# A change to a kernel

A Trainium2 kernel in raw Bass. Each change is traced through the code before it is run; then its result is given, and at the end why.

## The inputs

From the reference program:

~~~python
kernel_name = 'mk_conv_preact_d2_conv_nchw384_r2_940166'
~~~

The reference program's inputs, by name, type and shape:

~~~text
x: float32 [32, 192, 56, 56]
L0_conv_weight: float32 [192, 1, 31, 31]
L0_conv_bias_term: float32 [192]
L1_conv_weight_coord: float32 [1, 4, 2]
L1_conv_radius: float32 [1, 4, 1, 1]
L1_conv_weights: float32 [1, 192, 4]
~~~

## The kernel

This version passes the check below. Parts that the changes do not touch are left out, as marked.

~~~python
from contextlib import ExitStack
import concourse.bass as bass
from concourse import mybir
ALU = mybir.AluOpType
ACT = mybir.ActivationFunctionType
AX_X = mybir.AxisListType.X
F32 = mybir.dt.float32
F32R = mybir.dt.float32r
P = 128
B, C, H, W = 32, 192, 56, 56
GROUPS = 32
CG = C // GROUPS
BANDS = 4
HB = 16
HB_LAST = H - (BANDS - 1) * HB
RUN = HB * W
HALF = RUN // 2
HALVES = H * W // HALF
M = 2 * H
JW = W // 2
N = JW * B
BANK = 512
JH = JW // 2
WP = W + 2
JE = JH + 1
N_X = 2 * JE * B
N_OP = N_X + JE * B
CP = 96
CT = C // CP
K1, K2 = 31, 11
POINTS = 4
EPS = 1e-5
X_RING = 4
H_RING = 3
P_RING = 2
T_RING = 2
AHEAD = 2
FIRST, SECOND = 1, 2
PATTERN = ([(FIRST, 0), (FIRST, 1)] + [x for c in range(CG - 2) for x in ((SECOND, c), (FIRST, c + 2))]
           + [(SECOND, CG - 2), (SECOND, CG - 1)])
SLOTS = len(PATTERN)
FIRST_SLOTS = [s for s in range(SLOTS) if PATTERN[s][0] == FIRST]
SECOND_SLOTS = [s for s in range(SLOTS) if PATTERN[s][0] == SECOND]
NORM_STEPS = 24
class Filter:
    def __init__(self, K, first_pair):
        self.K = K
        self.pad = K // 2
        self.first_pair = first_pair
        self.offset = -1 - 2 * first_pair
        self.d0 = -((self.pad + self.offset + 1) // 2)
        self.D = (self.pad - self.offset + 1) // 2 - self.d0 + 1
        assert self.d0 % 2 == 0 and self.D % 2 == 0
        self.ms = range(self.d0 // 2, self.d0 // 2 + self.D // 2)
# ... lines 55 to 64 left out
        self.padded = self.L * self.period + self.margin * self.cell
    def taps(self, parity_in, parity_out):
        rest = parity_in - parity_out + self.offset + self.pad
        column = rest % 2
        return column, (column - rest) // 2 - self.d0, len(range(column, self.K, 2))
    def products(self):
        even, odd = (0, JE), (JE, JH)
        x0, x1 = (even, odd) if self.first_pair == 0 else (odd, even)
        return [
            (x0[0], 0, x0[1], JH + 1, [(m, 2 * m - self.d0) for m in self.ms]),
            (x1[0], self.first_pair, x1[1], JH, [(m, 2 * m + 1 - self.d0) for m in self.ms]),
            (2 * JE, -1, JE, JH, [(m, self.D + m - self.ms[0]) for m in self.ms]),
        ]
def slots(i):
    if isinstance(i, int) and i == 0:
        return FIRST_SLOTS
    if isinstance(i, int) and i == GROUPS:
        return SECOND_SLOTS
    return list(range(SLOTS))
def job(i, s):
    if isinstance(i, int) and i == 0:
        return FIRST_SLOTS.index(s)
    if isinstance(i, int) and i == GROUPS:
        return SLOTS * i - CG + SECOND_SLOTS.index(s)
    return i * SLOTS + (s - CG)
def channel(i, s):
    conv, c = PATTERN[s]
    return conv, (i if conv == FIRST else i - 1), c
def ring(i, s, size):
    return job(i if isinstance(i, int) else 1, s) % size
def later(i, s, k):
    here = slots(i)
    at = here.index(s) + k
    if at < len(here):
        return i, here[at]
    if isinstance(i, int) and i == GROUPS:
        return None
    return i + 1, slots(i + 1)[at - len(here)]
# ... lines 103 to 109 left out
MEASURED = {0: [0], 1: [1], 3: [2, 3], 5: [4, 5]}
NORM1_SLOT = FIRST_SLOTS[-1]
def norm2_slot(i):
    if isinstance(i, int) and i in (0, GROUPS):
        return None
    if isinstance(i, int) and i == GROUPS - 1:
        return SLOTS - AHEAD
    return SLOTS - 1
def norm2_ordinal(i):
    return 2 * GROUPS - 1 if isinstance(i, int) and i == GROUPS - 1 else i * 2 + 2
def positive(value):
    return not isinstance(value, int) or value > 0
def conv_norm_kernel(nc, x, weight1, bias, coord, radius, weight2, out):
    f1, f2 = Filter(K1, -1), Filter(K2, 0)
    with ExitStack() as ctx:
        def sb(name, shape, dt=F32):
            return ctx.enter_context(nc.sbuf_tensor(name, shape, dt))
        def sem(name):
            return ctx.enter_context(nc.semaphore(name))
        raw = sb("raw", [P, X_RING, CG * RUN])
        scratch = sb("scratch", [P, HB * WP])
        xt = sb("xt", [P, B + N_X])
        xs = sb("xs", [P, JE * B])
        x_hi = sb("x_hi", [P, H_RING, N_OP], F32R)
        x_lo = sb("x_lo", [P, H_RING, N_OP], F32R)
        p0 = sb("p0", [P, (JH + 1) * B])
        p1 = sb("p1", [P, JH * B])
        yt = sb("yt", [P, N])
        toep1 = sb("toep1", [P, T_RING, f1.block], F32R)
        toep2 = sb("toep2", [P, T_RING, f2.block], F32R)
        bias_all = sb("bias_all", [P, C])
        part1 = sb("part1", [P, 2, CG, 6])
        part2 = sb("part2", [P, 2, CG, 6])
        norm1 = sb("norm1", [P, 2])
        norm2 = sb("norm2", [P, 2])
# ... lines 145 to 147 left out
        small = sb("small", [B, 8])
# ... lines 149 to 157 left out
        acc = ctx.enter_context(nc.psum_tensor("acc", [P, P_RING, 3, BANK], F32))
        padded1 = nc.dram_tensor("padded1", [C, 2, f1.padded], F32)
        padded2 = nc.dram_tensor("padded2", [C, 2, f2.padded], F32)
        x_landed = sem("x_landed")
# ... lines 162 to 165 left out
        bufs_zeroed = sem("bufs_zeroed")
        area_zeroed = sem("area_zeroed")
        acc_zeroed = sem("acc_zeroed")
        last_band_zeroed = sem("last_band_zeroed")
        toep_zeroed = sem("toep_zeroed")
# ... lines 171 to 175 left out
        parts1_ready = sem("parts1_ready")
        parts2_ready = sem("parts2_ready")
        norm_chain = sem("norm_chain")
        var_ready = sem("var_ready")
        std_ready = sem("std_ready")
        xn_ready = sem("xn_ready")
        xt_ready = sem("xt_ready")
        xs_ready = sem("xs_ready")
        hi_ready = sem("hi_ready")
        lo_ready = sem("lo_ready")
        lo_sums_ready = sem("lo_sums_ready")
        conv_done = sem("conv_done")
        p01_done = sem("p01_done")
        p01_copied = sem("p01_copied")
        even_ready = sem("even_ready")
        odd_rest_ready = sem("odd_rest_ready")
        odd_ready = sem("odd_ready")
        y_ready = sem("y_ready")
        residual_added = sem("residual_added")
# ... lines 195 to 215 left out
        STAGES = [[(f1, 0, 0)], [(f1, 1, 0)], [(f2, 0, 0), (f2, 1, 2)]]
        LAID = [2 * sum(len(x) for x in STAGES[:k + 1]) for k in range(len(STAGES))]
        STORED = [2 + x for x in LAID]
        def x0_x1(tile):
            return tile.rearrange("p (j s b) -> p s j b", s=2, b=B)
        def apart(tile):
            return tile[:, 0:N_X].rearrange("p (s j b) -> p s j b", s=2, b=B)
        padded_image = scratch[:].rearrange("p (h w) -> p h w", w=WP)
        image = padded_image[:, :, 1:1 + W]
        def raw_rows(g, c):
            return raw_channel(g, c).rearrange("p (h w) -> p h w", w=W)
        def raw_channel(g, c):
            return raw[:, g % X_RING, c * RUN:(c + 1) * RUN]
        def band_rows(q):
            return HB if q < BANDS - 1 else HB_LAST
# ... lines 231 to 235 left out
        def blocks(tile):
            return tile.rearrange("p h (j e) -> p j h e", e=2)
# ... lines 238 to 299 left out
            def iteration(i):
                first = isinstance(i, int) and i == 0
                for s in slots(i):
                    n = job(i, s)
                    if positive(n):
                        sp.wait_ge(conv_done, n)
                        next_toeplitz(*earlier(i, s))
                    if first:
                        filters_and_first_loads(n)
                    if s == 1 and not (isinstance(i, int) and i < 2):
                        sp.wait_ge(residual_added, job(i, 0))
                        store(i - 2, CG // 2, CG)
                    if s == 4 and not (isinstance(i, int) and i + 2 >= GROUPS):
                        if positive(i - 1):
                            sp.wait_ge(out_stored, (i - 1) * (16 * BANDS * 2))
                        sp.wait_ge(x_landed, (i + 2) * (16 * BANDS))
                        load_x(i + 2)
                    if s == SECOND_SLOTS[CG // 2 - 1] + 2 and not first:
                        sp.wait_ge(residual_added, job(i, s - 2) + 1)
                        store(i - 1, 0, CG // 2)
# ... lines 320 to 332 left out
        def _(pool):
            def zero_last_band(g0, g1):
                missing = raw[B * (BANDS - 1):P, g0:g1].rearrange("p g (c n) -> p (g c) n", n=RUN)[:, :, HALF:RUN]
                nc.gpsimd.memset(missing, 0.0).then_inc(last_band_zeroed, 1)
            nc.gpsimd.memset(area[:, area_size // 2:], 0.0).then_inc(area_zeroed, 1)
            pool.wait_ge(area_zeroed, 1)
            nc.gpsimd.memset(toep1[:].bitcast(F32), 0.0).then_inc(toep_zeroed, 1)
            nc.gpsimd.memset(toep2[:].bitcast(F32), 0.0).then_inc(toep_zeroed, 1)
            pool.wait_ge(toep_zeroed, 2)
            zero_last_band(0, 1)
            pool.wait_ge(last_band_zeroed, 1)
            zero_last_band(1, X_RING)
            pool.wait_ge(last_band_zeroed, 2)
            def combine(i, s):
                n = job(i, s)
                pool.wait_ge(p01_copied, n * 2 + 2)
                if positive(n):
                    pool.wait_ge(y_ready, n)
                nc.gpsimd.tensor_tensor(x0_x1(yt[:])[:, 0], p0[:, 0:JH * B].rearrange("p (j b) -> p j b", b=B),
                                        p1[:].rearrange("p (j b) -> p j b", b=B), ALU.add).then_inc(even_ready, 1)
                pool.wait_ge(even_ready, n + 1)
                nc.gpsimd.tensor_tensor(p1[:], p0[:, B:(JH + 1) * B], p1[:], ALU.add).then_inc(odd_rest_ready, 1)
            def add_pairs(i, s):
                n = job(i, s)
                pool.wait_ge(xt_ready, n + 1)
                if positive(n):
                    pool.wait_ge(lo_sums_ready, n)
                start = B if PATTERN[s][0] == FIRST else 0
                pairs = x0_x1(xt[:, start:start + N_X])
                nc.gpsimd.tensor_tensor(xs[:].rearrange("p (j b) -> p j b", b=B), pairs[:, 0], pairs[:, 1], ALU.add
                                        ).then_inc(xs_ready, 1)
            def low_sums(i, s):
                n = job(i, s)
                h = ring(i, s, H_RING)
                pool.wait_ge(hi_ready, n * 2 + 2)
                nc.gpsimd.tensor_tensor(x_lo[:, h, N_X:N_OP], xs[:], x_hi[:, h, N_X:N_OP].bitcast(F32), ALU.subtract
                                        ).then_inc(lo_sums_ready, 1)
            for s in slots(0)[:AHEAD]:
                add_pairs(0, s)
                low_sums(0, s)
            def iteration(i):
                for s in slots(i):
                    combine(i, s)
                    after = later(i, s, AHEAD)
                    if after:
                        add_pairs(*after)
                        low_sums(*after)
            iteration(0)
            with pool.Fori(1, GROUPS - 1) as i:
                iteration(i)
            iteration(GROUPS - 1)
            iteration(GROUPS)
        @block.scalar
        def _(act):
            def high_part(i, s):
                n = job(i, s)
                act.wait_ge(xt_ready, n + 1)
                if positive(n - (H_RING - 1)):
                    act.wait_ge(conv_done, n - (H_RING - 1))
                h = ring(i, s, H_RING)
                nc.scalar.activation(apart(x_hi[:, h, :]), x0_x1(xt[:, B:B + N_X]), ACT.Copy).then_inc(hi_ready, 1)
                act.wait_ge(xs_ready, n + 1)
                nc.scalar.activation(x_hi[:, h, N_X:N_OP], xs[:], ACT.Copy).then_inc(hi_ready, 1)
            def copy_products(i, s):
                n = job(i, s)
                act.wait_ge(p01_done, n + 1)
                if positive(n):
                    act.wait_ge(odd_ready, n)
                acc_n = acc[:, ring(i, s, P_RING)]
                nc.scalar.activation(p0[:], acc_n[:, 0, 0:(JH + 1) * B], ACT.Copy).then_inc(p01_copied, 1)
                nc.scalar.activation(p1[:], acc_n[:, 1, 0:JH * B], ACT.Copy).then_inc(p01_copied, 1)
            def root(f):
                act.wait_ge(var_ready, f + 1)
                nc.scalar.activation(small[:, 5:6], small[:, 4:5], ACT.Sqrt).then_inc(std_ready, 1)
            def filters_high(k):
                done = LAID[k] - 2 * len(STAGES[k])
                if k > 0:
                    act.wait_ge(padded_stored, 16 * STORED[k - 1])
                else:
                    act.wait_ge(area_zeroed, 1)
                for f, t, place in STAGES[k]:
                    for e in range(2):
                        done += 1
                        act.wait_ge(taps_laid, done)
                        dst = padded_rows(f, place + e, 0).bitcast(F32R)
                        nc.scalar.activation(dst[:, :, :, 0:f.D], work(f, e), ACT.Copy).then_inc(w_hi_ready, 1)
                        nc.scalar.activation(dst[:, :, :, f.D:f.L], work_sums(f), ACT.Copy).then_inc(w_hi_ready, 1)
            filters_high(0)
            root(0)
            for s in slots(0)[:AHEAD]:
                high_part(0, s)
            def iteration(i):
                peeled = isinstance(i, int)
                for s in slots(i):
                    copy_products(i, s)
                    if s == NORM1_SLOT and not (peeled and (i == 0 or i >= GROUPS - 1)):
                        root(i * 2 + 1)
                    if s == norm2_slot(i):
                        root(norm2_ordinal(i))
                    after = later(i, s, AHEAD)
                    if after:
                        high_part(*after)
                    if peeled and i == 0:
                        k = job(i, s)
                        if k == CG - 1 - AHEAD:
                            root(1)
                        if k in (0, 2):
                            filters_high(k // 2 + 1)
                        if k == CG - 1:
                            root(2)
# ... lines 443 to 448 left out
        def _(dve):
            def normalisation(f, g, parts, parts_ready, norm):
                done = [0]
                def link(ins):
                    done[0] += 1
                    ins.then_inc(norm_chain, 1)
                def settle():
                    dve.wait_ge(norm_chain, f * NORM_STEPS + done[0])
                dve.wait_ge(parts_ready, (g + 1) * (2 * CG))
                nc.vector.memset(small[:, 1:2], 0.0)
                link(nc.vector.bn_aggr(agg[:, 0, :], parts[:, 0].rearrange("p c k -> p (c k)")))
# ... lines 460 to 490 left out
                for q in range(BANDS):
                    link(nc.vector.tensor_copy(norm[B * q:B * q + B, :], small[:, 6:8]))
                settle()
                assert done[0] == NORM_STEPS
            def statistics(parts, parts_ready, g, c):
                for k in range(2):
                    held = P if k == 0 else B * (BANDS - 1)
                    nc.vector.bn_stats(parts[0:held, k, c, :], raw_channel(g, c)[0:held, k * HALF:(k + 1) * HALF]
                                       ).then_inc(parts_ready, 1)
            def prepare(i, s):
                n = job(i, s)
                conv, g, c = channel(i, s)
                norm = norm1 if conv == FIRST else norm2
                if positive(n):
                    dve.wait_ge(xt_ready, n)
                if positive(n - AHEAD):
                    dve.wait_ge(residual_added, n - AHEAD)
                nc.vector.tensor_scalar(image, raw_rows(g, c), norm[:, 0:1], norm[:, 1:2],
                                        ALU.subtract, ALU.mult).then_inc(xn_ready, 1)
                dve.wait_ge(xn_ready, n + 1)
                if positive(n):
                    dve.wait_ge(lo_ready, n)
                    dve.wait_ge(xs_ready, n)
                nc.vector.transpose(xt[:, B:B + (JW + 1) * B].rearrange("p (j b) -> p j b", b=B),
                                    blocks(padded_image)[:, :, ::-1, :]).then_inc(xt_ready, 1)
            def low_part(i, s):
                n = job(i, s)
                h = ring(i, s, H_RING)
                dve.wait_ge(hi_ready, n * 2 + 1)
                nc.vector.tensor_tensor(apart(x_lo[:, h, :]), x0_x1(xt[:, B:B + N_X]),
                                        apart(x_hi[:, h, :].bitcast(F32)), ALU.subtract).then_inc(lo_ready, 1)
            def bring_back(i, s, prepared):
                n = job(i, s)
                dve.wait_ge(conv_done, n + 1)
                dve.wait_ge(odd_rest_ready, n + 1)
                nc.vector.tensor_tensor(x0_x1(yt[:])[:, 1],
                                        acc[:, ring(i, s, P_RING), 2, 0:JH * B].rearrange("p (j b) -> p j b", b=B),
                                        p1[:].rearrange("p (j b) -> p j b", b=B), ALU.subtract).then_inc(odd_ready, 1)
                dve.wait_ge(odd_ready, n + 1)
                dve.wait_ge(xt_ready, prepared)
                if positive(n):
                    dve.wait_ge(residual_added, n)
                nc.vector.transpose(blocks(image), yt[:].rearrange("p (j b) -> p j b", b=B)).then_inc(y_ready, 1)
            def add_residual(i, s):
                n = job(i, s)
                conv, g, c = channel(i, s)
                dve.wait_ge(y_ready, n + 1)
                if conv == FIRST:
                    nc.vector.scalar_tensor_tensor(raw_rows(g, c), image, bias_all[:, bass.ds(g * CG + c, 1)],
                                                   raw_rows(g, c), ALU.add, ALU.add).then_inc(residual_added, 1)
                else:
                    nc.vector.tensor_tensor(raw_rows(g, c), image, raw_rows(g, c), ALU.add
                                            ).then_inc(residual_added, 1)
            nc.vector.memset(area[:, 0:area_size // 2], 0.0).then_inc(bufs_zeroed, 1)
            nc.vector.memset(spare[:, work_start:work_start + 2 * work_size], 0.0).then_inc(bufs_zeroed, 1)
            nc.vector.memset(xt[:, 0:B], 0.0).then_inc(bufs_zeroed, 1)
            nc.vector.memset(xt[:, N_X:], 0.0).then_inc(bufs_zeroed, 1)
            nc.vector.memset(padded_image[:, :, ::WP - 1], 0.0).then_inc(bufs_zeroed, 1)
            dve.wait_ge(bufs_zeroed, 5)
            steps = [0]
            def step(ins):
                steps[0] += 1
                ins.then_inc(taps_chain, 1)
                dve.wait_ge(taps_chain, steps[0])
            def taps_11x11():
                for k in range(K2):
# ... lines 557 to 605 left out
            filters_low(0)
            nc.vector.memset(acc[B * (BANDS - 1):P], 0.0).then_inc(acc_zeroed, 1)
            dve.wait_ge(x_landed, 16 * BANDS)
            for c in range(CG):
                statistics(part1, parts1_ready, 0, c)
            normalisation(0, 0, part1, parts1_ready, norm1)
            dve.wait_ge(last_band_zeroed, 1)
            for s in slots(0)[:AHEAD]:
                prepare(0, s)
                low_part(0, s)
            taps_11x11()
            def iteration(i):
                peeled = isinstance(i, int)
                for s in slots(i):
                    conv, g, c = channel(i, s)
                    after = later(i, s, AHEAD)
                    measure_next = not (peeled and (i == 0 or i >= GROUPS - 1))
                    if s == 0 and measure_next:
                        dve.wait_ge(x_landed, (i + 2) * (16 * BANDS))
                    if s == norm2_slot(i):
                        normalisation(norm2_ordinal(i), i, part2, parts2_ready, norm2)
                    if after:
                        prepare(*after)
                    if measure_next:
                        for c1 in MEASURED.get(s, []):
                            statistics(part1, parts1_ready, i + 1, c1)
                        if s == NORM1_SLOT:
                            normalisation(i * 2 + 1, i + 1, part1, parts1_ready, norm1)
                    n = job(i, s)
                    bring_back(i, s, min(n + 1 + AHEAD, SLOTS * GROUPS) if isinstance(n, int) else n + (1 + AHEAD))
                    if after:
                        low_part(*after)
                    add_residual(i, s)
                    if conv == FIRST:
                        dve.wait_ge(residual_added, job(i, s) + 1)
                        nc.vector.memset(wait_carrier[:], 0.0)
                        statistics(part2, parts2_ready, i, c)
                    if peeled and n == CG - 1 - AHEAD:
                        dve.wait_ge(last_band_zeroed, 2)
                        dve.wait_ge(x_landed, 16 * BANDS * 2)
                        for c1 in range(CG):
                            statistics(part1, parts1_ready, 1, c1)
                        normalisation(1, 1, part1, parts1_ready, norm1)
                    if peeled and n in (0, 2):
                        filters_low(n // 2 + 1)
                if peeled and i == 0:
                    normalisation(2, 0, part2, parts2_ready, norm2)
# ... lines 653 to 658 left out
        def _(pe):
            pe.wait_ge(acc_zeroed, 1)
            def toeplitz(toep, f, place, part, k):
                return bass.AP(toep, place * f.block + k * f.slab + part, [[T_RING * f.block, P], [2, M]])
            def convolve(i, s, f, toep, place):
                h, p = ring(i, s, H_RING), ring(i, s, P_RING)
                for bank, (start, j_in, n_in, n_out, matrices) in enumerate(f.products()):
                    if bank == 2:
                        pe.wait_ge(lo_sums_ready, job(i, s) + 1)
                    matrices = sorted(matrices, key=lambda x: abs(x[0]))
                    for m, k in matrices:
                        j0, j1 = max(0, j_in - m), min(n_out, j_in + n_in - m)
                        dst = acc[0:M, p, bank, j0 * B:j1 * B]
                        cols = slice((start + j0 + m - j_in) * B, (start + j1 + m - j_in) * B)
                        for part, src in ((0, x_hi), (0, x_lo), (1, x_hi)):
                            last = nc.tensor.matmul(dst, toeplitz(toep, f, place, part, k), src[:, h, cols],
                                                    start=(m == 0 and part == 0 and src is x_hi),
                                                    stop=(m == matrices[-1][0] and part == 1), skip_group_check=True)
                    if bank == 1:
                        last.then_inc(p01_done, 1)
                return last
            def iteration(i):
                for s in slots(i):
                    n = job(i, s)
                    pe.wait_ge(lo_ready, n + 1)
                    if positive(n + 1 - P_RING):
                        pe.wait_ge(odd_ready, n + 1 - P_RING)
                    conv, g, c = channel(i, s)
                    f, toep, landed = (f1, toep1, toep1_landed) if conv == FIRST else (f2, toep2, toep2_landed)
                    pe.wait_ge(landed[c % T_RING], g * (16 * 2 * BANDS * CG // T_RING) + 16 * 2 * BANDS * (c // T_RING + 1))
                    last = convolve(i, s, f, toep, c % T_RING)
                    last.then_inc(conv_done, 1)
            iteration(0)
            with pe.Fori(1, GROUPS - 1) as i:
                iteration(i)
            iteration(GROUPS - 1)
            iteration(GROUPS)
_INS = ["x", "L0_conv_weight", "L0_conv_bias_term", "L1_conv_weight_coord", "L1_conv_radius", "L1_conv_weights"]
def kernel(**inputs):
# ... lines 698 to 702 left out
    for name in _INS:
        a = _np.ascontiguousarray(inputs[name])
        arrays[f"in_{name}_dram"] = a
        args.append(nc.dram_tensor(f"in_{name}_dram", a.shape, mybir.dt.from_np(a.dtype), kind="ExternalInput").ap())
    out = nc.dram_tensor("out_0_dram", (B, C, H, W), F32, kind="ExternalOutput").ap()
# ... lines 708 to 711 left out
~~~

## The check

Each version is built for the chip and then run in the instruction-level simulator with its race detector on. The run must end, and the outputs must be finite and agree with the reference within bounds. A version can fail by a data race, a semaphore race, a deadlock, NaN or inf, wrong values, a read of memory that it has not written, or a refusal by the build. The simulator fills memory that was never written with NaN and refuses most reads of bytes that still belong to an earlier tile.

## Change 1, to the kernel above

~~~diff
--- before.py
+++ after.py
@@ -23,8 +23,9 @@
 JH = JW // 2
 WP = W + 2
 JE = JH + 1
-N_X = 2 * JE * B
-N_OP = N_X + JE * B
+N_D = JE * B
+N_T = (2 * JE + 1) * B
+N_OP = 3 * N_D
 CP = 96
 CT = C // CP
 K1, K2 = 31, 11
@@ -34,6 +35,7 @@
 H_RING = 3
 P_RING = 2
 T_RING = 2
+I_RING = 2
 AHEAD = 2
 FIRST, SECOND = 1, 2
 PATTERN = ([(FIRST, 0), (FIRST, 1)] + [x for c in range(CG - 2) for x in ((SECOND, c), (FIRST, c + 2))]
@@ -41,7 +43,7 @@
 SLOTS = len(PATTERN)
 FIRST_SLOTS = [s for s in range(SLOTS) if PATTERN[s][0] == FIRST]
 SECOND_SLOTS = [s for s in range(SLOTS) if PATTERN[s][0] == SECOND]
-NORM_STEPS = 24
+NORM_STEPS = 25
 class Filter:
     def __init__(self, K, first_pair):
         self.K = K
@@ -68,12 +70,15 @@
         column = rest % 2
         return column, (column - rest) // 2 - self.d0, len(range(column, self.K, 2))
     def products(self):
-        even, odd = (0, JE), (JE, JH)
-        x0, x1 = (even, odd) if self.first_pair == 0 else (odd, even)
+        if self.first_pair == 0:
+            b, d1, d3 = (-1, JH), (-1, JE), (0, JE)
+        else:
+            b, d1, d3 = (-3, JE), (-3, JE), (-3, JE)
+        taps = range(self.D // 2)
         return [
-            (x0[0], 0, x0[1], JH + 1, [(m, 2 * m - self.d0) for m in self.ms]),
-            (x1[0], self.first_pair, x1[1], JH, [(m, 2 * m + 1 - self.d0) for m in self.ms]),
-            (2 * JE, -1, JE, JH, [(m, self.D + m - self.ms[0]) for m in self.ms]),
+            (0, *b, [(m, self.D + m) for m in taps]),
+            (JE, *d1, [(m, 2 * m) for m in taps]),
+            (2 * JE, *d3, [(m, 2 * m + 1) for m in taps]),
         ]
 def slots(i):
     if isinstance(i, int) and i == 0:
@@ -108,13 +113,17 @@
         return None
     return i - 1, slots(i - 1)[-1]
 MEASURED = {0: [0], 1: [1], 3: [2, 3], 5: [4, 5]}
-NORM1_SLOT = FIRST_SLOTS[-1]
-def norm2_slot(i):
-    if isinstance(i, int) and i in (0, GROUPS):
-        return None
-    if isinstance(i, int) and i == GROUPS - 1:
-        return SLOTS - AHEAD
-    return SLOTS - 1
+NORM1_SLOT = 7
+NORM2_SLOT = 10
+LAST_FIRST = FIRST_SLOTS[-1]
+def early_norm2(i):
+    return isinstance(i, int) and i in (0, GROUPS - 1)
+def late_norm2(i):
+    return not (isinstance(i, int) and i in (0, GROUPS - 1, GROUPS))
+def norm_ordinal(conv, g):
+    if conv == FIRST:
+        return 0 if isinstance(g, int) and g == 0 else g * 2 - 1
+    return norm2_ordinal(g)
 def norm2_ordinal(i):
     return 2 * GROUPS - 1 if isinstance(i, int) and i == GROUPS - 1 else i * 2 + 2
 def positive(value):
@@ -127,13 +136,12 @@
         def sem(name):
             return ctx.enter_context(nc.semaphore(name))
         raw = sb("raw", [P, X_RING, CG * RUN])
-        scratch = sb("scratch", [P, HB * WP])
-        xt = sb("xt", [P, B + N_X])
-        xs = sb("xs", [P, JE * B])
+        images = sb("images", [P, I_RING, HB * WP])
+        xt = sb("xt", [P, N_T])
+        xd = sb("xd", [P, 2 * N_D])
         x_hi = sb("x_hi", [P, H_RING, N_OP], F32R)
         x_lo = sb("x_lo", [P, H_RING, N_OP], F32R)
-        p0 = sb("p0", [P, (JH + 1) * B])
-        p1 = sb("p1", [P, JH * B])
+        p2 = sb("p2", [P, JH * B])
         yt = sb("yt", [P, N])
         toep1 = sb("toep1", [P, T_RING, f1.block], F32R)
         toep2 = sb("toep2", [P, T_RING, f2.block], F32R)
@@ -156,6 +164,7 @@
         hat = sb("hat", [CP, K2 * K2])
         taps2 = sb("taps2", [CP, CT, K2 * K2])
         acc = ctx.enter_context(nc.psum_tensor("acc", [P, P_RING, 3, BANK], F32))
+        y_image = ctx.enter_context(nc.psum_tensor("y_image", [P, 2 * BANK], F32))
         padded1 = nc.dram_tensor("padded1", [C, 2, f1.padded], F32)
         padded2 = nc.dram_tensor("padded2", [C, 2, f2.padded], F32)
         x_landed = sem("x_landed")
@@ -180,17 +189,18 @@
         std_ready = sem("std_ready")
         xn_ready = sem("xn_ready")
         xt_ready = sem("xt_ready")
-        xs_ready = sem("xs_ready")
-        hi_ready = sem("hi_ready")
-        lo_ready = sem("lo_ready")
-        lo_sums_ready = sem("lo_sums_ready")
+        xd_ready = sem("xd_ready")
+        hi_b_ready = sem("hi_b_ready")
+        hi_d_ready = sem("hi_d_ready")
+        lo_b_ready = sem("lo_b_ready")
+        lo_d_ready = sem("lo_d_ready")
+        p2_done = sem("p2_done")
+        p1_done = sem("p1_done")
         conv_done = sem("conv_done")
-        p01_done = sem("p01_done")
-        p01_copied = sem("p01_copied")
+        p2_copied = sem("p2_copied")
         even_ready = sem("even_ready")
-        odd_rest_ready = sem("odd_rest_ready")
         odd_ready = sem("odd_ready")
-        y_ready = sem("y_ready")
+        image_ready = sem("image_ready")
         residual_added = sem("residual_added")
         out_stored = sem("out_stored")
         x_dram = x.rearrange("b (g c) h w -> b g c (h w)", c=CG)
@@ -218,10 +228,18 @@
         STORED = [2 + x for x in LAID]
         def x0_x1(tile):
             return tile.rearrange("p (j s b) -> p s j b", s=2, b=B)
-        def apart(tile):
-            return tile[:, 0:N_X].rearrange("p (s j b) -> p s j b", s=2, b=B)
-        padded_image = scratch[:].rearrange("p (h w) -> p h w", w=WP)
-        image = padded_image[:, :, 1:1 + W]
+        def pairs(tile):
+            return tile.rearrange("p (j b) -> p j b", b=B)
+        def image(k):
+            return images[:, k, :].rearrange("p (h w) -> p h w", w=WP)
+        def even_pairs(first, count):
+            return xt[:, 2 * first * B:(2 * first + 2 * count - 1) * B].rearrange(
+                "p (j b) -> p j b", b=B)[:, ::2]
+        def odd_pairs(first, count):
+            return xt[:, (2 * first + 1) * B:(2 * first + 2 * count) * B].rearrange(
+                "p (j b) -> p j b", b=B)[:, ::2]
+        def middle(s):
+            return (odd_pairs(0, JE), JE) if PATTERN[s][0] == FIRST else (even_pairs(1, JH), JH)
         def raw_rows(g, c):
             return raw_channel(g, c).rearrange("p (h w) -> p h w", w=W)
         def raw_channel(g, c):
@@ -343,40 +361,25 @@
             pool.wait_ge(last_band_zeroed, 1)
             zero_last_band(1, X_RING)
             pool.wait_ge(last_band_zeroed, 2)
-            def combine(i, s):
-                n = job(i, s)
-                pool.wait_ge(p01_copied, n * 2 + 2)
-                if positive(n):
-                    pool.wait_ge(y_ready, n)
-                nc.gpsimd.tensor_tensor(x0_x1(yt[:])[:, 0], p0[:, 0:JH * B].rearrange("p (j b) -> p j b", b=B),
-                                        p1[:].rearrange("p (j b) -> p j b", b=B), ALU.add).then_inc(even_ready, 1)
-                pool.wait_ge(even_ready, n + 1)
-                nc.gpsimd.tensor_tensor(p1[:], p0[:, B:(JH + 1) * B], p1[:], ALU.add).then_inc(odd_rest_ready, 1)
-            def add_pairs(i, s):
+            def differences(i, s):
                 n = job(i, s)
                 pool.wait_ge(xt_ready, n + 1)
                 if positive(n):
-                    pool.wait_ge(lo_sums_ready, n)
-                start = B if PATTERN[s][0] == FIRST else 0
-                pairs = x0_x1(xt[:, start:start + N_X])
-                nc.gpsimd.tensor_tensor(xs[:].rearrange("p (j b) -> p j b", b=B), pairs[:, 0], pairs[:, 1], ALU.add
-                                        ).then_inc(xs_ready, 1)
-            def low_sums(i, s):
-                n = job(i, s)
-                h = ring(i, s, H_RING)
-                pool.wait_ge(hi_ready, n * 2 + 2)
-                nc.gpsimd.tensor_tensor(x_lo[:, h, N_X:N_OP], xs[:], x_hi[:, h, N_X:N_OP].bitcast(F32), ALU.subtract
-                                        ).then_inc(lo_sums_ready, 1)
+                    pool.wait_ge(lo_d_ready, n)
+                d1, d3 = pairs(xd[:, 0:N_D]), pairs(xd[:, N_D:2 * N_D])
+                if PATTERN[s][0] == FIRST:
+                    nc.gpsimd.tensor_tensor(d1, even_pairs(0, JE), odd_pairs(0, JE), ALU.subtract).then_inc(xd_ready, 1)
+                    nc.gpsimd.tensor_tensor(d3, even_pairs(1, JE), odd_pairs(0, JE), ALU.subtract).then_inc(xd_ready, 1)
+                else:
+                    nc.gpsimd.tensor_tensor(d1, odd_pairs(0, JE), even_pairs(1, JE), ALU.subtract).then_inc(xd_ready, 1)
+                    nc.gpsimd.tensor_tensor(d3, odd_pairs(0, JE), even_pairs(0, JE), ALU.subtract).then_inc(xd_ready, 1)
             for s in slots(0)[:AHEAD]:
-                add_pairs(0, s)
-                low_sums(0, s)
+                differences(0, s)
             def iteration(i):
                 for s in slots(i):
-                    combine(i, s)
                     after = later(i, s, AHEAD)
                     if after:
-                        add_pairs(*after)
-                        low_sums(*after)
+                        differences(*after)
             iteration(0)
             with pool.Fori(1, GROUPS - 1) as i:
                 iteration(i)
@@ -384,23 +387,34 @@
             iteration(GROUPS)
         @block.scalar
         def _(act):
-            def high_part(i, s):
+            def normalise(i, s):
+                n = job(i, s)
+                conv, g, c = channel(i, s)
+                norm = norm1 if conv == FIRST else norm2
+                if c == 0:
+                    act.wait_ge(norm_chain, (norm_ordinal(conv, g) + 1) * NORM_STEPS)
+                if positive(n - 1):
+                    act.wait_ge(xt_ready, n - 1)
+                nc.scalar.activation(image(ring(i, s, I_RING))[:, :, 1:1 + W], raw_rows(g, c), ACT.Identity,
+                                     bias=norm[:, 0:1], scale=norm[:, 1:2]).then_inc(xn_ready, 1)
+            def high_b(i, s):
                 n = job(i, s)
                 act.wait_ge(xt_ready, n + 1)
                 if positive(n - (H_RING - 1)):
                     act.wait_ge(conv_done, n - (H_RING - 1))
-                h = ring(i, s, H_RING)
-                nc.scalar.activation(apart(x_hi[:, h, :]), x0_x1(xt[:, B:B + N_X]), ACT.Copy).then_inc(hi_ready, 1)
-                act.wait_ge(xs_ready, n + 1)
-                nc.scalar.activation(x_hi[:, h, N_X:N_OP], xs[:], ACT.Copy).then_inc(hi_ready, 1)
-            def copy_products(i, s):
-                n = job(i, s)
-                act.wait_ge(p01_done, n + 1)
+                source, held = middle(s)
+                nc.scalar.activation(pairs(x_hi[:, ring(i, s, H_RING), 0:held * B]), source, ACT.Copy
+                                     ).then_inc(hi_b_ready, 1)
+            def high_d(i, s):
+                n = job(i, s)
+                act.wait_ge(xd_ready, n * 2 + 2)
+                nc.scalar.activation(x_hi[:, ring(i, s, H_RING), N_D:N_OP], xd[:], ACT.Copy).then_inc(hi_d_ready, 1)
+            def copy_p2(i, s):
+                n = job(i, s)
+                act.wait_ge(p2_done, n + 1)
                 if positive(n):
                     act.wait_ge(odd_ready, n)
-                acc_n = acc[:, ring(i, s, P_RING)]
-                nc.scalar.activation(p0[:], acc_n[:, 0, 0:(JH + 1) * B], ACT.Copy).then_inc(p01_copied, 1)
-                nc.scalar.activation(p1[:], acc_n[:, 1, 0:JH * B], ACT.Copy).then_inc(p01_copied, 1)
+                nc.scalar.activation(p2[:], acc[:, ring(i, s, P_RING), 0, 0:JH * B], ACT.Copy).then_inc(p2_copied, 1)
             def root(f):
                 act.wait_ge(var_ready, f + 1)
                 nc.scalar.activation(small[:, 5:6], small[:, 4:5], ACT.Sqrt).then_inc(std_ready, 1)
@@ -420,26 +434,31 @@
             filters_high(0)
             root(0)
             for s in slots(0)[:AHEAD]:
-                high_part(0, s)
+                normalise(0, s)
+                high_b(0, s)
+                high_d(0, s)
+            normalise(*later(0, 0, AHEAD))
             def iteration(i):
                 peeled = isinstance(i, int)
                 for s in slots(i):
-                    copy_products(i, s)
+                    after, then = later(i, s, AHEAD), later(i, s, AHEAD + 1)
+                    if after:
+                        high_b(*after)
                     if s == NORM1_SLOT and not (peeled and (i == 0 or i >= GROUPS - 1)):
                         root(i * 2 + 1)
-                    if s == norm2_slot(i):
+                    if s == NORM2_SLOT and late_norm2(i):
                         root(norm2_ordinal(i))
-                    after = later(i, s, AHEAD)
+                    copy_p2(i, s)
                     if after:
-                        high_part(*after)
-                    if peeled and i == 0:
-                        k = job(i, s)
-                        if k == CG - 1 - AHEAD:
-                            root(1)
-                        if k in (0, 2):
-                            filters_high(k // 2 + 1)
-                        if k == CG - 1:
-                            root(2)
+                        high_d(*after)
+                    if peeled and i == 0 and job(i, s) == CG - 1 - AHEAD:
+                        root(1)
+                    if s == LAST_FIRST and early_norm2(i):
+                        root(norm2_ordinal(i))
+                    if then:
+                        normalise(*then)
+                    if peeled and i == 0 and job(i, s) in (0, 2):
+                        filters_high(job(i, s) // 2 + 1)
             iteration(0)
             with act.Fori(1, GROUPS - 1) as i:
                 iteration(i)
@@ -447,7 +466,7 @@
             iteration(GROUPS)
         @block.vector
         def _(dve):
-            def normalisation(f, g, parts, parts_ready, norm):
+            def normalisation(f, g, parts, parts_ready, norm, normalised=None):
                 done = [0]
                 def link(ins):
                     done[0] += 1
@@ -456,6 +475,8 @@
                     dve.wait_ge(norm_chain, f * NORM_STEPS + done[0])
                 dve.wait_ge(parts_ready, (g + 1) * (2 * CG))
                 nc.vector.memset(small[:, 1:2], 0.0)
+                if normalised is not None:
+                    dve.wait_ge(xn_ready, normalised)
                 link(nc.vector.bn_aggr(agg[:, 0, :], parts[:, 0].rearrange("p c k -> p (c k)")))
                 link(nc.vector.bn_aggr(agg[0:B * (BANDS - 1), 1, :],
                                        parts[0:B * (BANDS - 1), 1].rearrange("p c k -> p (c k)")))
@@ -487,6 +508,8 @@
                 link(nc.vector.tensor_scalar(small[:, 0:1], small[:, 3:4], -0.5, 1.5, ALU.mult, ALU.add))
                 settle()
                 link(nc.vector.tensor_tensor(small[:, 7:8], small[:, 7:8], small[:, 0:1], ALU.mult))
+                settle()
+                link(nc.vector.scalar_tensor_tensor(small[:, 6:7], small[:, 6:7], -1.0, small[:, 7:8], ALU.mult, ALU.mult))
                 settle()
                 for q in range(BANDS):
                     link(nc.vector.tensor_copy(norm[B * q:B * q + B, :], small[:, 6:8]))
@@ -497,56 +520,72 @@
                     held = P if k == 0 else B * (BANDS - 1)
                     nc.vector.bn_stats(parts[0:held, k, c, :], raw_channel(g, c)[0:held, k * HALF:(k + 1) * HALF]
                                        ).then_inc(parts_ready, 1)
-            def prepare(i, s):
-                n = job(i, s)
-                conv, g, c = channel(i, s)
-                norm = norm1 if conv == FIRST else norm2
-                if positive(n):
-                    dve.wait_ge(xt_ready, n)
-                if positive(n - AHEAD):
-                    dve.wait_ge(residual_added, n - AHEAD)
-                nc.vector.tensor_scalar(image, raw_rows(g, c), norm[:, 0:1], norm[:, 1:2],
-                                        ALU.subtract, ALU.mult).then_inc(xn_ready, 1)
+            def transpose_in(i, s):
+                n = job(i, s)
                 dve.wait_ge(xn_ready, n + 1)
                 if positive(n):
-                    dve.wait_ge(lo_ready, n)
-                    dve.wait_ge(xs_ready, n)
-                nc.vector.transpose(xt[:, B:B + (JW + 1) * B].rearrange("p (j b) -> p j b", b=B),
-                                    blocks(padded_image)[:, :, ::-1, :]).then_inc(xt_ready, 1)
-            def low_part(i, s):
+                    dve.wait_ge(lo_b_ready, n)
+                    dve.wait_ge(xd_ready, n * 2)
+                nc.vector.transpose(pairs(xt[:, B:B + (JW + 1) * B]),
+                                    blocks(image(ring(i, s, I_RING)))[:, :, ::-1, :]).then_inc(xt_ready, 1)
+            def low_b(i, s):
                 n = job(i, s)
                 h = ring(i, s, H_RING)
-                dve.wait_ge(hi_ready, n * 2 + 1)
-                nc.vector.tensor_tensor(apart(x_lo[:, h, :]), x0_x1(xt[:, B:B + N_X]),
-                                        apart(x_hi[:, h, :].bitcast(F32)), ALU.subtract).then_inc(lo_ready, 1)
-            def bring_back(i, s, prepared):
-                n = job(i, s)
-                dve.wait_ge(conv_done, n + 1)
-                dve.wait_ge(odd_rest_ready, n + 1)
-                nc.vector.tensor_tensor(x0_x1(yt[:])[:, 1],
-                                        acc[:, ring(i, s, P_RING), 2, 0:JH * B].rearrange("p (j b) -> p j b", b=B),
-                                        p1[:].rearrange("p (j b) -> p j b", b=B), ALU.subtract).then_inc(odd_ready, 1)
+                source, held = middle(s)
+                dve.wait_ge(hi_b_ready, n + 1)
+                nc.vector.tensor_tensor(pairs(x_lo[:, h, 0:held * B]), source,
+                                        pairs(x_hi[:, h, 0:held * B].bitcast(F32)), ALU.subtract).then_inc(lo_b_ready, 1)
+            def low_d(i, s):
+                n = job(i, s)
+                h = ring(i, s, H_RING)
+                dve.wait_ge(hi_d_ready, n + 1)
+                nc.vector.tensor_tensor(x_lo[:, h, N_D:N_OP], xd[:], x_hi[:, h, N_D:N_OP].bitcast(F32), ALU.subtract
+                                        ).then_inc(lo_d_ready, 1)
+            def outer(i, s, parity, bank, ready):
+                conv, g, c = channel(i, s)
+                y = pairs(yt[:])[:, parity::2]
+                product = pairs(acc[:, ring(i, s, P_RING), bank, 0:JH * B])
+                if conv == FIRST:
+                    nc.vector.scalar_tensor_tensor(y, product, bias_all[:, bass.ds(g * CG + c, 1)], pairs(p2[:]),
+                                                   ALU.add, ALU.add).then_inc(ready, 1)
+                else:
+                    nc.vector.tensor_tensor(y, product, pairs(p2[:]), ALU.add).then_inc(ready, 1)
+            def even_outputs(i, s):
+                n = job(i, s)
+                dve.wait_ge(p1_done, n + 1)
+                dve.wait_ge(p2_copied, n + 1)
+                if positive(n):
+                    dve.wait_ge(image_ready, n)
+                outer(i, s, 0, 1, even_ready)
+            def odd_outputs(i, s):
+                dve.wait_ge(conv_done, job(i, s) + 1)
+                outer(i, s, 1, 2, odd_ready)
+            def transpose_out(i, s):
+                n = job(i, s)
+                dve.wait_ge(even_ready, n + 1)
                 dve.wait_ge(odd_ready, n + 1)
-                dve.wait_ge(xt_ready, prepared)
                 if positive(n):
                     dve.wait_ge(residual_added, n)
-                nc.vector.transpose(blocks(image), yt[:].rearrange("p (j b) -> p j b", b=B)).then_inc(y_ready, 1)
+                nc.vector.transpose(pairs(y_image[:, 0:N]), pairs(yt[:])).then_inc(image_ready, 1)
             def add_residual(i, s):
                 n = job(i, s)
                 conv, g, c = channel(i, s)
-                dve.wait_ge(y_ready, n + 1)
-                if conv == FIRST:
-                    nc.vector.scalar_tensor_tensor(raw_rows(g, c), image, bias_all[:, bass.ds(g * CG + c, 1)],
-                                                   raw_rows(g, c), ALU.add, ALU.add).then_inc(residual_added, 1)
-                else:
-                    nc.vector.tensor_tensor(raw_rows(g, c), image, raw_rows(g, c), ALU.add
-                                            ).then_inc(residual_added, 1)
+                dve.wait_ge(image_ready, n + 1)
+                rows = raw_rows(g, c).rearrange("p h (j e) -> p h j e", e=2)
+                nc.vector.tensor_tensor(rows, y_image[:, 0:N].rearrange("p (j h e) -> p h j e", h=HB, e=2), rows, ALU.add
+                                        ).then_inc(residual_added, 1)
+            def statistics2(i, s):
+                dve.wait_ge(residual_added, job(i, s) + 1)
+                nc.vector.memset(wait_carrier[:], 0.0)
+                conv, g, c = channel(i, s)
+                statistics(part2, parts2_ready, g, c)
             nc.vector.memset(area[:, 0:area_size // 2], 0.0).then_inc(bufs_zeroed, 1)
             nc.vector.memset(spare[:, work_start:work_start + 2 * work_size], 0.0).then_inc(bufs_zeroed, 1)
             nc.vector.memset(xt[:, 0:B], 0.0).then_inc(bufs_zeroed, 1)
-            nc.vector.memset(xt[:, N_X:], 0.0).then_inc(bufs_zeroed, 1)
-            nc.vector.memset(padded_image[:, :, ::WP - 1], 0.0).then_inc(bufs_zeroed, 1)
-            dve.wait_ge(bufs_zeroed, 5)
+            nc.vector.memset(xt[:, N_T - B:], 0.0).then_inc(bufs_zeroed, 1)
+            for k in range(I_RING):
+                nc.vector.memset(image(k)[:, :, ::WP - 1], 0.0).then_inc(bufs_zeroed, 1)
+            dve.wait_ge(bufs_zeroed, 4 + I_RING)
             steps = [0]
             def step(ins):
                 steps[0] += 1
@@ -611,45 +650,50 @@
             normalisation(0, 0, part1, parts1_ready, norm1)
             dve.wait_ge(last_band_zeroed, 1)
             for s in slots(0)[:AHEAD]:
-                prepare(0, s)
-                low_part(0, s)
+                transpose_in(0, s)
+                low_b(0, s)
+                low_d(0, s)
             taps_11x11()
             def iteration(i):
                 peeled = isinstance(i, int)
                 for s in slots(i):
                     conv, g, c = channel(i, s)
-                    after = later(i, s, AHEAD)
+                    n = job(i, s)
+                    after, before = later(i, s, AHEAD), earlier(i, s)
                     measure_next = not (peeled and (i == 0 or i >= GROUPS - 1))
-                    if s == 0 and measure_next:
-                        dve.wait_ge(x_landed, (i + 2) * (16 * BANDS))
-                    if s == norm2_slot(i):
-                        normalisation(norm2_ordinal(i), i, part2, parts2_ready, norm2)
                     if after:
-                        prepare(*after)
+                        transpose_in(*after)
+                    if before and PATTERN[before[1]][0] == FIRST and not (early_norm2(before[0]) and before[1] == LAST_FIRST):
+                        statistics2(*before)
                     if measure_next:
+                        if s == 0:
+                            dve.wait_ge(x_landed, (i + 2) * (16 * BANDS))
                         for c1 in MEASURED.get(s, []):
                             statistics(part1, parts1_ready, i + 1, c1)
                         if s == NORM1_SLOT:
-                            normalisation(i * 2 + 1, i + 1, part1, parts1_ready, norm1)
-                    n = job(i, s)
-                    bring_back(i, s, min(n + 1 + AHEAD, SLOTS * GROUPS) if isinstance(n, int) else n + (1 + AHEAD))
+                            normalisation(i * 2 + 1, i + 1, part1, parts1_ready, norm1, job(i, LAST_FIRST) + 1)
+                    if s == NORM2_SLOT and late_norm2(i):
+                        normalisation(norm2_ordinal(i), i, part2, parts2_ready, norm2, job(i, SLOTS - 1) + 1)
+                    even_outputs(i, s)
                     if after:
-                        low_part(*after)
+                        low_b(*after)
+                    odd_outputs(i, s)
+                    transpose_out(i, s)
+                    if after:
+                        low_d(*after)
                     add_residual(i, s)
-                    if conv == FIRST:
-                        dve.wait_ge(residual_added, job(i, s) + 1)
-                        nc.vector.memset(wait_carrier[:], 0.0)
-                        statistics(part2, parts2_ready, i, c)
-                    if peeled and n == CG - 1 - AHEAD:
+                    if peeled and i == 0 and n == CG - 1 - AHEAD:
                         dve.wait_ge(last_band_zeroed, 2)
                         dve.wait_ge(x_landed, 16 * BANDS * 2)
                         for c1 in range(CG):
                             statistics(part1, parts1_ready, 1, c1)
-                        normalisation(1, 1, part1, parts1_ready, norm1)
-                    if peeled and n in (0, 2):
+                        normalisation(1, 1, part1, parts1_ready, norm1, job(0, LAST_FIRST) + 1)
+                    if s == LAST_FIRST and early_norm2(i):
+                        statistics2(i, s)
+                        normalisation(norm2_ordinal(i), i, part2, parts2_ready, norm2,
+                                      None if i == 0 else job(i, SLOTS - 1) + 1)
+                    if peeled and i == 0 and n in (0, 2):
                         filters_low(n // 2 + 1)
-                if peeled and i == 0:
-                    normalisation(2, 0, part2, parts2_ready, norm2)
             iteration(0)
             with dve.Fori(1, GROUPS - 1) as i:
                 iteration(i)
@@ -661,33 +705,33 @@
             def toeplitz(toep, f, place, part, k):
                 return bass.AP(toep, place * f.block + k * f.slab + part, [[T_RING * f.block, P], [2, M]])
             def convolve(i, s, f, toep, place):
-                h, p = ring(i, s, H_RING), ring(i, s, P_RING)
-                for bank, (start, j_in, n_in, n_out, matrices) in enumerate(f.products()):
-                    if bank == 2:
-                        pe.wait_ge(lo_sums_ready, job(i, s) + 1)
-                    matrices = sorted(matrices, key=lambda x: abs(x[0]))
+                n, h, p = job(i, s), ring(i, s, H_RING), ring(i, s, P_RING)
+                done = (p2_done, p1_done, conv_done)
+                for bank, (start, shift, held, matrices) in enumerate(f.products()):
+                    if bank == 1:
+                        pe.wait_ge(lo_d_ready, n + 1)
+                    def outputs(m):
+                        return max(0, -(m + shift)), min(JH, held - (m + shift))
+                    matrices = sorted(matrices, key=lambda x: outputs(x[0])[0] - outputs(x[0])[1])
                     for m, k in matrices:
-                        j0, j1 = max(0, j_in - m), min(n_out, j_in + n_in - m)
+                        j0, j1 = outputs(m)
                         dst = acc[0:M, p, bank, j0 * B:j1 * B]
-                        cols = slice((start + j0 + m - j_in) * B, (start + j1 + m - j_in) * B)
+                        cols = slice((start + j0 + m + shift) * B, (start + j1 + m + shift) * B)
                         for part, src in ((0, x_hi), (0, x_lo), (1, x_hi)):
                             last = nc.tensor.matmul(dst, toeplitz(toep, f, place, part, k), src[:, h, cols],
-                                                    start=(m == 0 and part == 0 and src is x_hi),
+                                                    start=(m == matrices[0][0] and part == 0 and src is x_hi),
                                                     stop=(m == matrices[-1][0] and part == 1), skip_group_check=True)
-                    if bank == 1:
-                        last.then_inc(p01_done, 1)
-                return last
+                    last.then_inc(done[bank], 1)
             def iteration(i):
                 for s in slots(i):
                     n = job(i, s)
-                    pe.wait_ge(lo_ready, n + 1)
+                    pe.wait_ge(lo_b_ready, n + 1)
                     if positive(n + 1 - P_RING):
                         pe.wait_ge(odd_ready, n + 1 - P_RING)
                     conv, g, c = channel(i, s)
                     f, toep, landed = (f1, toep1, toep1_landed) if conv == FIRST else (f2, toep2, toep2_landed)
                     pe.wait_ge(landed[c % T_RING], g * (16 * 2 * BANDS * CG // T_RING) + 16 * 2 * BANDS * (c // T_RING + 1))
-                    last = convolve(i, s, f, toep, c % T_RING)
-                    last.then_inc(conv_done, 1)
+                    convolve(i, s, f, toep, c % T_RING)
             iteration(0)
             with pe.Fori(1, GROUPS - 1) as i:
                 iteration(i)
~~~

### Trace

1. Hunks in order.
- Constants: `N_X` gives way to `N_D` = 480, `N_T` = 992, `N_OP` = 1440; `I_RING` = 2; `NORM_STEPS` 25.
- `products()`: banks become middle, d1, d3.
- Norm slots: 7 and 10, with early and late variants.
- Buffers: `scratch`, `xs`, `p0`, `p1` leave; `images`, `xd`, `p2` and PSUM `y_image` arrive.
- Semaphores are renamed or split.
- Pool: `differences` replaces `combine`, `add_pairs` and `low_sums`.
- ACT: gains `normalise`; has `high_b`, `high_d`, `copy_p2`.
- DVE: loses `prepare`'s normalisation; gains `transpose_in`, `outer`, `transpose_out` into PSUM, `statistics2`.
- PE: new start flags, shifts and three done semaphores.

2. Is the algebra kept? The old outputs are even = H0·x0 + H1·x1 and odd = H0·x1 + H1·x0', with x0' = x0 one pair later. The new ones are (H0+H1)·x1 + H0·(x0−x1) and (H0+H1)·x1 + H1·(x0'−x1), which are equal. The slabs `D + m`, `2 * m`, `2 * m + 1` are the old slabs with m moved by `ms[0]`. `work_sums` is left out, but its slab plays the old role.

3. Indices, f1: d0 = −8, D = 16, ms −4..3. Old x1[k] is xt pair 3+2k and x0[k] is pair 2+2k. New middle entry q is pair 1+2q = x1[q−1], and q = j + m − 3 = j + m_old + 1. d1 is pair 2q minus pair 1+2q = x0[q−1] − x1[q−1]; d3 takes pair 2+2q = x0[q]. All agree. f2: d0 = −2, D = 6. The middle is pair 2+2q with shift −1, held 14; d3 is pair 1+2q minus pair 2q with shift 0. These agree too. Pairs 0 and 30 are zeroed by `xt[:, 0:B]` and `xt[:, N_T - B:]`; the transpose fills pairs 1..29.

4. Does the starting matmul cover its bank? f1: m = 3 gives outputs 0..14. f2: m = 1, 1, 0 give 0..14. Sorting by length puts a full cover first, so later partial ones accumulate, as the Trainium skill's PSUM page describes for a first matmul clearing bits.

5. PSUM: `acc` takes 2·3 banks and `y_image` 4096 bytes, two banks, so 8 in all. `transpose_out` writes fp32. Each of `outer` and `add_residual` has one PSUM input, which VectorE allows. The view `"p (j h e) -> p h j e"` matches the old `blocks(image)` order. Partitions 112..127 of `acc` were zeroed by the `acc[B * (BANDS - 1):P]` memset.

6. Reuse. x_hi slot for job n+2: `high_b` waits conv_done ≥ n, so job n−1 is finished. `xd`: Pool waits lo_d_ready ≥ n. xt: `transpose_in` waits lo_b_ready ≥ n and xd_ready ≥ 2n. images: job n reuses the image of n−2 and waits xt_ready ≥ n−1. acc bank 1: could PE overwrite while the even output of n−2 still reads? `low_d(n)` follows `transpose_out(n-2)`, which waited even_ready, and PE waits lo_d_ready ≥ n+1 before bank 1. Closed. p2: before `copy_p2(n)`, `high_b(n+2)` waits xt_ready ≥ n+3, whose transpose follows `transpose_out(n-1)`.

7. Does the norm ordering hang? Group 0, n = 3: normalisation(1) waits xn_ready ≥ 6. ACT normalises jobs 0, 1, 2 up front, then 3, 4, 5 at slots n = 0, 1, 2, giving 6. ACT's `root(1)` at n = 3 precedes `normalise(6)`. Middle trip, slot 7: the wait is xn_ready ≥ job(9)+1, already met by `transpose_in` of slot 9. Slot 10 is alike for slot 11. Last, i = 31, s = 9: the wait is for slot 11's job, normalised at ACT slot 8. Ordinals run 0, 1, 2, 3 … 61, 62, 63 on both sides. The added step makes 25 links, and `settle()` stands before it. norm[:,0] is −mean·rstd, right for Identity's scale·in + bias.

8. Who writes the bytes that `normalise` reads? `raw_rows(g, c)` spans all 128 partitions and 16 rows. For partitions 96..127 the upper 448 values are no image rows; Pool writes them: `nc.gpsimd.memset(missing, 0.0).then_inc(last_band_zeroed, 1)`, call (0, 1) for group 0. In the old code the reader was DVE in `prepare`, after `dve.wait_ge(last_band_zeroed, 1)`.
The reader is now ACT. Which waits precede `normalise(0, 0)`? `filters_high(0)`: area_zeroed ≥ 1 (Pool's first memset, two toep memsets earlier) and taps_laid. `root(0)`: var_ready ≥ 1. Then norm_chain ≥ 25. `if positive(n - 1)` is false for n = 0.

9. Could norm_chain ≥ 25 carry the order? DVE executes `normalisation(0, 0, part1, parts1_ready, norm1)` first and only then `dve.wait_ge(last_band_zeroed, 1)`. All 25 increments come before that wait. The statistics do not help: `held` is 96 for k = 1, so they do not touch the missing half. x_landed covers loaded rows, not these. So no printed edge leads from Pool's memset of raw[96:128, 0] to ACT's first read of it.
Job 1 is safe: `high_b(0, 0)` waits xt_ready ≥ 1, and that transpose follows the DVE wait. Group 1 is safe: `dve.wait_ge(last_band_zeroed, 2)` stands before normalisation(1). Only job 0 is exposed.

10. Left out and able to matter: `filters_and_first_loads`, `load_x`, `filters_low`, `taps_11x11`, and parts of `normalisation`. A wait on last_band_zeroed there cannot be excluded, but the printed DVE wait is the one that served this purpose. The Trainium skill's overview says engines run independently and order only through semaphores. In practice the memset probably lands long before the filters are laid, so values would likely come out right while the accesses remain unordered.

11. Space grows by 3712 bytes per partition (images +3712, xd−xs +1920, p2−p0−p1 −1920); the total cannot be formed since `block` is left out.

12. Weighing: arithmetic, rings and norm schedule close. The one open place is ACT's read of group 0, channel 0's last-band padding against Pool's memset, unordered on the printed lines. The forecast is a data race found at the first `normalise`.

Verdict before the run: it fails with a data race (chance of passing: 27 in 100).

### Result

The version failed with a data race.

~~~text
RaceCondition: Single-core race (core 0)
READ(raw) without proper synchronization with prior op WRITE(raw) which is Pool instruction #8, but this READ is only synchronized with Pool instructions through #5.
Prior Instruction I-1186 :  PL Memset wait:S[toep_zeroed]>=2 out=[dt.float32@raw_set+2064832:[[21504, 32], [896, 6], [1, 448]]] mode=Const constant=0  update:S[last_band_zeroed]++1
Current Instruction I-1384 : ACT Activation wait:S[norm_chain]>=25 out=[dt.float32@images_set+1:[[1856, 128], [58, 16], [1, 56]]] in=[dt.float32@raw_set:[[21504, 128], [1, 896]], dt.float32@norm1_set:[[2, 128], [1, 1]], dt.float32@norm1_set+1:[[2, 128], [1, 1]], 0] func=ActivationFunctionType.Identity  update:S[xn_ready]++1
~~~

## Trying a fix

Steps 8 and 9 found this fault: the READ is `normalise(0, 0)` waiting only `norm_chain` >= 25, and Pool instruction #8 is the memset updating `last_band_zeroed`; the ACT read reaches Pool only through #5. ACT needs its own wait for that memset.

~~~diff
--- before.py
+++ after.py
@@ -434,4 +434,5 @@
             filters_high(0)
             root(0)
+            act.wait_ge(last_band_zeroed, 1)
             for s in slots(0)[:AHEAD]:
                 normalise(0, s)
~~~

ACT now waits for the first padding memset before any read of group 0. Pool's second memset waits for that same count, so its increment is ordered after the counted one and makes no semaphore race. Pool reaches the memset without ACT, so no cycle arises. Group 1 is ordered through DVE's wait for 2. The risk left is a second fault behind this first stop, in the new rings, the PSUM image or the values. Chance of passing: 80 in 100.

The patched version passed the check.

The run confirms, in the simulator (the patched version was not run on a chip), that the added wait cures the fault. ACT now has its own order behind the first padding memset, and the rest of change 1 stands. The patch gives up only ACT's freedom to start `normalise(0, 0)` before that memset ends.

## Why change 1 failed

The architecture page of the Trainium skill gives the rule: engines run independently, ordered only by semaphores, and unsynchronised access is a real hazard. Before the change, DVE's wait stood directly ahead of `prepare`, on the engine that read the bytes. A chip run is exposed whenever the memset is late; it probably lands long before (not run), and whether stale padding would alter the output rests partly on left-out lines.

The trace in hindsight. The forecast was right. Steps 8 and 9 decided it by asking which waits precede `normalise(0, 0)` and finding that 25 `norm_chain` increments precede the DVE wait.

One step overreaches: step 6 orders `p2` through `high_b(n+2)`, but the last two jobs have no job n+2, so there only the `odd_ready` wait and DVE's own order remain, which the patched version keeps. This had no part in the fault.

Step 10 left open a hidden wait on `last_band_zeroed` in left-out code; the message settles that none ordered this pair. Its remark that values would likely come out right is a guess and was not run. The patched version's pass also supports, in the simulator, the closing of the remaining risks in steps 2 to 7, with the `xn_ready` wait inside `normalisation` where change 1 put it.

To carry over. When a change moves a read of a buffer to another engine, list every semaphore that guarded the old reader and check that the new engine waits on each, or on something whose increment is ordered after the writes that they guarded. A count completed before the old wait does not by itself carry that order.
